# A change to a kernel

A Trainium2 kernel in raw Bass. Each change is traced through the code before it is run; then its result is given, and at the end why.

## The inputs

From the reference program:

~~~python
kernel_name = 'mk_adaln_d1_jaxref_r8_68e664'
_drawn_inputs = setup_inputs
def setup_inputs(seed: int=0):
    np.random.seed(seed)
    _w = jnp.asarray
    def _L0_attn_setup():
        import jax, jax.numpy as jnp
        import numpy as np
        N_HEADS = 16
        HIDDEN = 128
        HEAD_DIM = 64
        BSZ = 4
        SEQ = 128
        SCALE = HEAD_DIM ** (-0.5)
        key = jax.random.key(seed)
        k_x, k_q, k_k, k_v, k_o = jax.random.split(key, 5)
        s = HIDDEN ** (-0.5)
        return {'x': jax.random.normal(k_x, (BSZ, SEQ, HIDDEN), dtype=jnp.float32), 'wq': jax.random.normal(k_q, (N_HEADS * HEAD_DIM, HIDDEN), dtype=jnp.float32) * s, 'wk': jax.random.normal(k_k, (N_HEADS * HEAD_DIM, HIDDEN), dtype=jnp.float32) * s, 'wv': jax.random.normal(k_v, (N_HEADS * HEAD_DIM, HIDDEN), dtype=jnp.float32) * s, 'wo': jax.random.normal(k_o, (HIDDEN, N_HEADS * HEAD_DIM), dtype=jnp.float32) * s}
    _L0_attn_in = _L0_attn_setup()
    def _L0_ffn_setup():
        import jax, jax.numpy as jnp
        import numpy as np
        NUM_EXPERTS = 8
        TOP_K = 2
        ROUTE_SCALE = 1.0
        DIM = 128
        HID = 128
        B, S = (2, 512)
        key = jax.random.key(seed)
        ks = jax.random.split(key, 9)
        sc = 0.05
        return {'x': jax.random.normal(ks[0], (B, S, DIM), dtype=jnp.float32), 'gate_w': jax.random.normal(ks[1], (NUM_EXPERTS, DIM), dtype=jnp.float32) * sc, 'w1': jax.random.normal(ks[2], (NUM_EXPERTS, HID, DIM), dtype=jnp.float32) * sc, 'w2': jax.random.normal(ks[3], (NUM_EXPERTS, DIM, HID), dtype=jnp.float32) * sc, 'w3': jax.random.normal(ks[4], (NUM_EXPERTS, HID, DIM), dtype=jnp.float32) * sc, 'sw1': jax.random.normal(ks[5], (HID, DIM), dtype=jnp.float32) * sc, 'sw2': jax.random.normal(ks[6], (DIM, HID), dtype=jnp.float32) * sc, 'sw3': jax.random.normal(ks[7], (HID, DIM), dtype=jnp.float32) * sc, 'expert_bias': jnp.zeros((NUM_EXPERTS,), dtype=jnp.float32)}
    _L0_ffn_in = _L0_ffn_setup()
    _L0_c = _w((lambda *s: np.random.randn(*s).astype(np.float32) * 0.05)(1, 128))
    _L0_wmod = _w((lambda *s: np.random.randn(*s).astype(np.float32) * 0.05)(128, 6 * 128) * 128 ** (-0.5))
    _d = {'L0_attn_x': _L0_attn_in['x'], 'L0_attn_wq': _L0_attn_in['wq'], 'L0_attn_wk': _L0_attn_in['wk'], 'L0_attn_wv': _L0_attn_in['wv'], 'L0_attn_wo': _L0_attn_in['wo'], 'L0_ffn_gate_w': _L0_ffn_in['gate_w'], 'L0_ffn_w1': _L0_ffn_in['w1'], 'L0_ffn_w2': _L0_ffn_in['w2'], 'L0_ffn_w3': _L0_ffn_in['w3'], 'L0_ffn_sw1': _L0_ffn_in['sw1'], 'L0_ffn_sw2': _L0_ffn_in['sw2'], 'L0_ffn_sw3': _L0_ffn_in['sw3'], 'L0_ffn_expert_bias': _L0_ffn_in['expert_bias'], 'L0_c': _L0_c, 'L0_wmod': _L0_wmod}
    _x0 = _d['L0_attn_x']
    _d['L0_attn_x'] = jax.random.normal(jax.random.fold_in(jax.random.key(seed), 1), (1, 2048, 128), dtype=_x0.dtype)
    del _x0
    return _d
def setup_inputs(seed=0):
    import zlib
    import numpy as np
    out = dict(_drawn_inputs(seed))
    spreads = {'L0_ffn_expert_bias': (0.0, 0.8)}
    factors = {'L0_ffn_gate_w': 6.704,
     'L0_ffn_w1': 5.904,
     'L0_ffn_w2': 5.826,
     'L0_ffn_w3': 5.79,
     'L0_ffn_sw1': 8.0,
     'L0_ffn_sw2': 8.0,
     'L0_ffn_sw3': 8.0}
    for name, (base, spread) in spreads.items():
        noise = np.random.default_rng([zlib.crc32(name.encode()), seed]).standard_normal(out[name].shape)
        drawn = base * np.exp(spread * noise) if base else spread * noise
        out[name] = jnp.asarray(drawn.astype(out[name].dtype))
    for name, factor in factors.items():
        out[name] = (out[name] * factor).astype(out[name].dtype)
    return out
~~~

## The kernel

This version passes the check below. Parts that the changes do not touch are left out, as marked.

~~~python
from contextlib import ExitStack
import concourse.bass as bass
from concourse import mybir
F32 = mybir.dt.float32
F32R = mybir.dt.float32r
ALU = mybir.AluOpType
ACT = mybir.ActivationFunctionType
AX = mybir.AxisListType
P = 128
TOKENS, DIM = 2048, 128
HEADS, HEAD_DIM = 16, 64
BLOCKS = TOKENS // P
CHUNKS = HEADS
POSITIONS = P * CHUNKS
HALF = POSITIONS // 2
BANK = 512
TILES = CHUNKS
PAIRS = TILES // 2
UNITS = 2 * HEADS
EXPERTS, HID = 8, 128
SCALE = HEAD_DIM ** -0.5
EPS = 1e-5
PROBS = 8
PV_BANK, JOB_BANK, PEAK_BANK = 4, 5, 6
# ... lines 25 to 37 stand in the diff
READY_BLOCKS = 12
PROJECTIONS = [("q", 0), ("k", 0), ("k", 1), ("q", 1), ("v", 0), ("v", 1)]
def key_tile(kt):
    return kt // 8, kt % 8 // 2, kt % 2
def chunk_of(kt):
    half, pair, odd = key_tile(kt)
    return half * 8 + pair * 2 + odd
def side_jobs(half, sums=True, project=True, pairs=True, early=True, last_unit=False):
    places = [[] for _ in range(4 * PAIRS)]
    for place, (kind, i) in LONG_JOBS[half].items():
        if sums if kind in ("sum", "out") else pairs if kind == "shift" else project:
            places[place].append((kind, i))
    if pairs:
        for i in range(EARLY_PAIRS, PEAK_PAIRS):
            places[2 * (i - EARLY_PAIRS) + 1].append(("pair", i))
    if early:
        for i in range(EARLY_PAIRS):
            places[2 * (PEAK_PAIRS - EARLY_PAIRS + i) + 1].append(("pair", i))
    if project:
# ... lines 57 to 63 stand in the diff
            places[place].append(job)
    return [places[4 * step:4 * step + 4] for step in range(PAIRS)]
def build(nc, x, wq, wk, wv, wo, gate_w, w1, w2, w3, sw1, sw2, sw3, expert_bias, cond, wmod, out):
    with ExitStack() as ctx:
        def sb(name, shape, dt=F32):
            return ctx.enter_context(nc.sbuf_tensor(name, shape, dt))
        def sem(name):
            return ctx.enter_context(nc.semaphore(name))
# ... lines 72 to 82 left out
        k_hi = sb("k_hi", [P, 2, HALF], F32R)
        k_swap_hi = sb("k_swap_hi", [P, 2, HALF], F32R)
        d_hi = sb("d_hi", [P, 2, HALF], F32R)
# ... lines 86 to 92 stand in the diff
        minus_col = sb("minus_col", [P, 1])
        v_sb = sb("v_sb", [P, 2, CHUNKS * HEAD_DIM])
        probs = sb("probs", [P, PROBS, HALF])
# ... lines 96 to 102 stand in the diff
        ident = sb("ident", [P, P])
        ones = sb("ones", [P, P])
        eps = sb("eps", [P, 1])
# ... lines 106 to 120 left out
        earlier = sb("earlier", [P, EXPERTS, EXPERTS])
        ps = ctx.enter_context(nc.psum_tensor("ps", [P, 8, BANK], F32))
# ... lines 123 to 127 left out
        first_loaded = sem("first_loaded")
        x_loaded, cond_loaded, wmod_loaded = sem("x_loaded"), sem("cond_loaded"), sem("wmod_loaded")
        w_loaded = {n: sem(n + "_loaded") for n in ("wq", "wk", "wv", "wo", "ffn", "small")}
        consts, minus_ready, shifts_zero = sem("consts"), sem("minus_ready"), sem("shifts_zero")
        cond_exp, mod_ready, mod_psum = sem("cond_exp"), sem("mod_ready"), sem("mod_psum")
        ln_step, std_ready = sem("ln_step"), sem("std_ready")
        normed, normed_pool = sem("normed"), sem("normed_pool")
        folded = sem("folded")
        first_turned = sem("first_turned")
        turned = sem("turned")
        kept = sem("kept")
        warm, shift_ln_ready = sem("warm"), sem("shift_ln_ready")
        dve_chain = sem("dve_chain")
        head_copied = sem("head_copied")
        job_full, job_free = sem("job_full"), sem("job_free")
# ... lines 143 to 155 stand in the diff
        PROLOGUE_JOBS = len(PROJECTIONS) + 1
        def jobs_at(t):
            return PROLOGUE_JOBS if isinstance(t, int) and t == 0 else t * (2 * JOBS_PER_HEAD) + (PROLOGUE_JOBS - 1)
        class Job:
            def __init__(self, earlier, bank=JOB_BANK):
                self.earlier, self.full = earlier, earlier + 1
                self.ps = ps[:, bank, :]
        class Tail:
            def __init__(self, n):
                self.n, self.full = n, n + 1
                self.bank = PEAK_BANK + n % 2 if n < TAIL_PAIRED else PEAK_BANK + 1
                self.earlier = n - 1 if n < TAIL_PAIRED else n
# ... lines 168 to 178 stand in the diff
                for half in (0, 1):
                    final_head = last and p == 1
                    plan = side_jobs(half, sums=not (first and p == 0 and half == 0), project=not final_head,
# ... lines 182 to 192 stand in the diff
                                         for s in plan for pl in s for kind, _ in pl)
        LAST_SUM = Job(LAST_JOBS, PEAK_BANK + 1)
        TAIL = [("turn", 0), ("turn", 1), ("turn", 2), ("logits", 0), ("weights", 0), ("weights", 1), ("weights", 2),
# ... lines 196 to 237 left out
        def layernorm_apply(eng, src, dst, blocks):
            for b in blocks:
                eng.tensor_scalar(dst[:, b, :], src[:, b, :], mean_var[:, b, 0:1], rstd[:, b:b + 1],
                                  ALU.subtract, ALU.mult).then_inc(normed, 1)
# ... lines 242 to 264 left out
        weights_ready = sem("weights_ready")
        select_ready = sem("select_ready")
        bcast, bcast_kept = sem("bcast"), sem("bcast_kept")
        weighted_ready = sem("weighted_ready")
        ups, silued, inner_ready, inner_w_ready = sem("ups"), sem("silued"), sem("inner_ready"), sem("inner_w_ready")
        downs, out_ready = sem("downs"), sem("out_ready")
# ... lines 271 to 277 left out
        def spread(pe, m):
# ... lines 279 to 281 left out
            if e == 0:
                pe.wait_ge(tail_free, tail("weights", g).full)
# ... lines 284 to 290 left out
        def keep_spread(act, m):
# ... lines 292 to 298 left out
            act.copy(token_weight[n % 4], ps[:, n % 2, :]).then_inc(bcast_kept, 1)
        def weigh_tokens(pool, m):
# ... lines 301 to 307 left out
            pool.tensor_tensor(weighted[m % 2], hT[:, g * BANK:(g + 1) * BANK], token_weight[n % 4],
                               ALU.mult).then_inc(weighted_ready, 1)
        def ffn_pe(pe, tail_job, project):
# ... lines 311 to 322 left out
            for m in range(ITEMS):
# ... lines 324 to 330 left out
                if m == 0:
                    pe.wait_ge(o_copied, UNITS)
                if m == 1:
                    pe.wait_ge(job_free, LAST_JOBS)
                    pe.wait_ge(mid_ready, HEADS - 1)
# ... lines 336 to 342 stand in the diff
                    tail_job(*LATE_AFTER[m])
            down(ITEMS - 1)
        def gating_act(act, kind, i):
            job = tail(kind, i)
            act.wait_ge(tail_full, job.full)
            cols = slice(i * BANK, (i + 1) * BANK)
# ... lines 349 to 351 left out
            if kind == "logits":
                blocks = gating_blocks(i)
                act.activation(gate_exp[:, blocks[0]:blocks[-1] + 1, :],
                               job.ps[:, 0:len(blocks) * EXPERTS].rearrange("p (b e) -> p b e", e=EXPERTS), ACT.Exp,
                               scale=-1.0).then_inc(tail_free, 1)
            if kind == "weights":
                act.copy(weightT[:, cols], job.ps[0:LOW_ROW + EXPERTS, :]).then_inc(tail_free, 1)
# ... lines 359 to 374 left out
        def gate(dve, link, i):
            dve.wait_ge(tail_free, tail("logits", i).full)
# ... lines 377 to 394 left out
            dve.tensor_tensor(weight_nat[:, at, LOW_ROW:LOW_ROW + EXPERTS], gate_den[:, at], weight_hi[:, at, :],
                              ALU.subtract).then_inc(weights_ready, 1)
        def ffn_dve(dve, link):
# ... lines 398 to 404 left out
            for m in range(ITEMS):
# ... lines 406 to 409 left out
                if e == EXPERTS:
                    dve.tensor_tensor(inner_w[m % 2], silu_sb[m % 2], banks(m)[1], ALU.mult).then_inc(inner_ready, 1)
                    dve.wait_ge(inner_ready, m + 1)
                    dve.engine_nop().then_inc(inner_w_ready, 1)
                else:
                    dve.tensor_tensor(inner[m % 2], silu_sb[m % 2], banks(m)[1], ALU.mult).then_inc(inner_ready, 1)
                    dve.wait_ge(inner_ready, m + 1)
                    dve.tensor_tensor(inner_w[m % 2], inner[m % 2], token_weight[routed(m) % 4],
                                      ALU.mult).then_inc(inner_w_ready, 1)
                if m == LATE_STATS:
                    dve.wait_ge(mid_ready, HEADS)
# ... lines 421 to 429 left out
        def ffn_store(sp):
            for g in range(GROUPS):
                sp.wait_ge(out_ready, g + 1)
                sp.dma_start(out[0, g * BANK:(g + 1) * BANK, :].rearrange("(b p) d -> p b d", p=P),
                             x_out[g % 2].rearrange("p (b d) -> p b d", d=DIM)).then_inc(stored[g % 2], 16)
            for n in (0, 1):
                sp.wait_ge(stored[n], 16 * (GROUPS // 2))
        @block.sync
        def _(sp):
            sp.dma_start(x_in[:, 0, :], x[0, 0:P, :]).then_inc(first_loaded, 16)
            sp.dma_start(wmod_nat[:, 0:768], wmod).then_inc(wmod_loaded, 16)
# ... lines 441 to 444 left out
            sp.dma_start(x_in[:, 1:16, :], x[0, P:2048, :].rearrange("(b p) d -> p b d", p=P)).then_inc(x_loaded, 16)
            sp.dma_start(wv_nat.rearrange("p (b d) -> p b d", d=DIM),
                         wv.rearrange("(b p) d -> p b d", p=P)).then_inc(w_loaded["wv"], 16)
            sp.dma_start(wo_nat, wo.rearrange("h (c d) -> h c d", d=P)).then_inc(w_loaded["wo"], 16)
            sp.dma_start(gate_nat[:, :], gate_w).then_inc(w_loaded["small"], 16)
            sp.dma_start(bias_row[:, :], expert_bias.rearrange("(a e) -> a e", a=1)).then_inc(w_loaded["small"], 16)
            def send_shift(job, target_half):
                sp.wait_ge(job_free, job.full)
# ... lines 453 to 457 left out
            def swap(parity, i, src, dst, signal):
                cols = slice(i * BANK, (i + 1) * BANK)
                for at, to in ((HEAD_DIM, 0), (0, HEAD_DIM)):
                    sp.dma_start(dst[to:to + HEAD_DIM, parity, cols].bitcast(F32),
                                 src[at:at + HEAD_DIM, parity, cols].bitcast(F32)).then_inc(signal, 16)
# ... lines 463 to 471 stand in the diff
            sp.dma_start(w3_nat, w3.rearrange("e f d -> f e d")).then_inc(w_loaded["ffn"], 16)
            sp.dma_start(w2_nat, w2.rearrange("e d f -> d e f")).then_inc(w_loaded["ffn"], 16)
            sp.dma_start(sw1_nat, sw1).then_inc(w_loaded["ffn"], 16)
# ... lines 475 to 482 stand in the diff
                local = 0
                for p, half, head, unit, plan in units(t):
                    for places in plan:
                        for jobs in places:
                            for kind, i in jobs:
# ... lines 488 to 499 stand in the diff
            act.dma_start(cond_c[:, 0:1], cond.rearrange("a d -> d a")).then_inc(cond_loaded, 16)
            act.wait_ge(consts, 4)
# ... lines 502 to 504 left out
            act.activation(cond_c[:, 1:2], cond_c[:, 0:1], ACT.Exp, scale=-1.0).then_inc(cond_exp, 1)
# ... lines 506 to 521 left out
            def side(job, kind, i, parity):
                cols = slice(i * BANK, (i + 1) * BANK)
                if kind in ("q", "k"):
                    act.wait_ge(job_full, job.full)
                    act.copy((q_hi if kind == "q" else k_hi)[:, parity, cols], job.ps).then_inc(hi_ready, 1)
                    if kind == "k":
                        act.copy(k_raw[:, P + i * BANK:P + (i + 1) * BANK], job.ps).then_inc(raw_ready, 1)
# ... lines 529 to 546 stand in the diff
                if (kind, i) == ("pair", 0):
                    for n in range(len(FIRST_SETUP), len(FIRST_SETUP + SECOND_SETUP)):
                        keep_setup(n)
# ... lines 550 to 556 left out
                    act.activation(wo_nat, wo_nat, ACT.Copy, scale=mod[:, 2:3]).then_inc(folded, 1)
                    act.wait_ge(w_loaded["ffn"], 96)
                    act.activation(w2_nat, w2_nat, ACT.Copy, scale=mod[:, 5:6]).then_inc(folded, 1)
                    act.activation(sw2_nat, sw2_nat, ACT.Copy, scale=mod[:, 5:6]).then_inc(folded, 1)
                    act.activation(std[:, 0:1], eps[:, :], ACT.Exp)
                if kind == "pair":
                    for n in setup_after.get(i, []):
                        keep_setup(n)
                if kind == "v" and i == 0:
                    act.wait_ge(kept, len(SETUP))
# ... lines 567 to 576 stand in the diff
                    if half == 0 and not last_head:
                        copy_head(head + 1)
                    for step, places in enumerate(plan):
                        for place, jobs in enumerate(places):
                            if place < 2:
                                kt = 2 * step + place
                                act.wait_ge(scored, unit * TILES + (kt + 1))
                                if not (first and kt < PROBS):
                                    old = kt - PROBS
                                    if kt % 2 == 0:
                                        act.wait_ge(pv_done, unit * PAIRS + (old // 2 + 1))
                                    act.wait_ge(added, unit * (TILES - 1) + (adds(old % TILES)
                                                - (TILES - 1 if old < 0 else 0)))
                                act.activation(probs[:, kt % PROBS, :],
                                               ps[:, 2 * place:2 * place + 2, :].rearrange("p a b -> p (a b)"),
                                               ACT.Exp, scale=SCALE).then_inc(exped, 1)
# ... lines 593 to 611 stand in the diff
            keep_spread(act, 1)
            ffn_act(act)
        @block.gpsimd
        def _(pool):
            pool.memset(ident[:, :], 0.0).then_inc(consts, 1)
            pool.memset(ones[:, :], 1.0).then_inc(consts, 1)
# ... lines 618 to 622 left out
            pool.memset(earlier[:, :, :], 0.0).then_inc(consts, 1)
            pool.wait_ge(consts, 5)
            for e in range(1, EXPERTS):
                pool.memset(earlier[:, e, 0:e], 1.0).then_inc(consts, 1)
            pool.wait_ge(shift_ln_ready, 1)
            for b in range(POOL_FROM, BLOCKS):
                pool.tensor_scalar(x_mid[:, b, :], x_in[:, b, :], mean_var[:, b, 0:1], rstd[:, b:b + 1],
                                   ALU.subtract, ALU.mult).then_inc(normed_pool, 1)
            def add_tile(unit, half, kt):
                pool.wait_ge(exped, unit * TILES + (kt + 1))
                total = acc[:, half, :]
                if kt > 1:
                    pool.wait_ge(added, unit * (TILES - 1) + (kt - 1))
                pool.tensor_tensor(total, total if kt > 1 else probs[:, 0, :], probs[:, kt % PROBS, :],
                                   ALU.add).then_inc(added, 1)
            def body(t):
# ... lines 639 to 645 stand in the diff
        def _(dve):
            links = [0]
            def link(ins):
                links[0] += 1
                ins.then_inc(dve_chain, 1)
                dve.wait_ge(dve_chain, links[0])
# ... lines 652 to 654 left out
            dve.tensor_tensor(cond_c[:, 1:2], cond_c[:, 0:1], cond_c[:, 3:4], ALU.mult).then_inc(mod_psum, 1)
# ... lines 656 to 664 left out
            dve.tensor_scalar(h_head[:, :], ps[:, 4, 0:P], mod[:, 1:2], mod[:, 0:1],
                              ALU.mult, ALU.add).then_inc(head_copied, 1)
            gates = mod[:, 2:6:3]
            link(dve.tensor_scalar(mod_t[:, 0, :], gates, 0.0, None, ALU.is_ge))
            link(dve.tensor_scalar(mod_t[:, 1, :], mod_t[:, 0, :], 2.0, -1.0, ALU.mult, ALU.add))
            link(dve.tensor_tensor(mod_t[:, 2, :], mod_t[:, 1, :], gates, ALU.mult))
            link(dve.tensor_scalar(mod_t[:, 3, :], mod_t[:, 2, :], 0.25, None, ALU.max))
            dve.tensor_tensor(gates, mod_t[:, 3, :], mod_t[:, 1, :], ALU.mult).then_inc(mod_ready, 1)
            dve.wait_ge(consts, 3)
            link(dve.tensor_tensor(minus_col[:, :], ident[:, 0:1], ident[:, HEAD_DIM:HEAD_DIM + 1], ALU.add))
            dve.tensor_scalar(minus[:, :], minus_col[:, 0:1].broadcast_to([P, P]), -1.0, None,
                              ALU.mult).then_inc(minus_ready, 1)
            dve.tensor_scalar(k_raw[:, 0:P], ones[:, :], 0.0, None, ALU.mult)
            dve.tensor_scalar(shifts[:, :, :].rearrange("p a b -> p (a b)"),
                              ones[:, 0:1].broadcast_to([P, 2 * BANK]), 0.0, None, ALU.mult).then_inc(shifts_zero, 1)
            def low_q(job, i, parity, casts):
                cols = slice(i * BANK, (i + 1) * BANK)
                dve.wait_ge(hi_ready, casts)
                dve.tensor_tensor(q_lo[:, parity, cols], job.ps, q_hi[:, parity, cols],
# ... lines 684 to 696 stand in the diff
                                  ALU.max).then_inc(peak_free, 1)
                if i == PEAK_PAIRS - 1:
# ... lines 699 to 701 left out
            def keep_shift(job, target_unit, target_half):
                dve.wait_ge(job_full, job.full)
                if not (isinstance(target_unit, int) and target_unit < 2):
                    dve.wait_ge(shift_ready, target_unit * 32 - 32)
                dve.tensor_copy(shift_sb[:, target_half, :], job.ps[0:8, 0:P]).then_inc(job_free, 1)
            def invert(part, job):
                n = BANK // INVERSES
# ... lines 709 to 721 stand in the diff
                dve.tensor_tensor(x_mid[:, at, :], job.ps[:, 0:DIM][:, None, :], x_in[:, at, :],
                                  ALU.add).then_inc(mid_ready, 1)
            jobs = 0
            for kind, i in PROLOGUE:
                if (kind, i) == ("pair", 0):
# ... lines 727 to 729 left out
                    link(dve.tensor_tensor(shift_ln[:, :], mean_var[:, :, 0], rstd[:, :], ALU.mult))
                    dve.tensor_scalar(shift_ln[:, :], shift_ln[:, :], -1.0, None, ALU.mult).then_inc(shift_ln_ready, 1)
                if kind == "pair":
                    pair(i % PEAK_PAIRS, i, i // PEAK_PAIRS, PEAK_BANK - i % 2 * 2)
                if kind == "q":
                    low_q(Job(jobs, PROLOGUE_BANKS[jobs]), i, 0, PROJECTIONS.index((kind, i)) + 1)
# ... lines 736 to 742 stand in the diff
            def body(t):
                local = 0
                for p, half, head, unit, plan in units(t):
                    last_unit = isinstance(t, int) and t == END_T and p == 1 and half == 1
                    if last_unit:
                        dve.wait_ge(mid_ready, READY_BLOCKS)
                        layernorm_stats(dve, link, x_mid, range(READY_BLOCKS))
                        layernorm_rstd(dve, link, range(READY_BLOCKS), 3)
                        layernorm_apply(dve, x_mid, x_in, range(READY_BLOCKS))
                        make_select(dve)
                        link(dve.memset(weight_nat, 0.0))
                    for places in plan:
                        for jobs in places:
                            for kind, i in jobs:
                                job = Job(jobs_at(t) + local)
                                if kind == "pair":
                                    target = unit + (1 if i >= EARLY_PAIRS else 2)
                                    pair(i, target * PEAK_PAIRS + i, target, PEAK_BANK)
                                if kind == "low q":
                                    low_q(Job(jobs_at(t) + (local - 1)), i, 1 - p,
                                          head * CASTS + (CASTS + PROJECTIONS.index(("q", i)) + 1))
# ... lines 764 to 770 stand in the diff
                                    scale_outputs(Job(jobs_at(t) + (local - 1)), unit, 1 - half)
                                if kind == "out":
                                    add_head(head - 1, job)
                                if kind == "shift":
                                    keep_shift(job, unit + 1, 1 - half)
                                if kind == "logits":
# ... lines 777 to 783 stand in the diff
            add_head(HEADS - 1, LAST_SUM)
            ffn_dve(dve, link)
        @block.tensor
        def _(pe):
# ... lines 788 to 832 left out
                mm = pe.matmul(ps[:, 5, i:i + 1], wmod_nat[:, i * P:(i + 1) * P], cond_c[:, 1:2], start=True, stop=True)
            mm.then_inc(mod_psum, 1)
            turn_weights(2)
            turn_weights(3)
            def side(job, kind, i, heads_copied):
                pe.wait_ge(job_free, job.earlier)
                if kind in ("q", "k"):
                    if kind == "q" and i == 0:
                        pe.wait_ge(head_copied, heads_copied)
                    w = wqT if kind == "q" else wkT
                    for k in range(4):
                        at = i * BANK + k * P
# ... lines 845 to 849 left out
            def pair(i, pairs_earlier, target_head, target_parity, target_half, bank, banks_used=1):
# ... lines 851 to 859 left out
                cols = slice(stretch % 2 * BANK, (stretch % 2 + 1) * BANK)
# ... lines 861 to 865 left out
            def turn_shift(job, target_unit, head_before):
                pe.wait_ge(job_free, job.earlier)
# ... lines 868 to 871 left out
            def tail_job(kind, i):
                job = tail(kind, i)
                if job.n == 0:
                    pe.wait_ge(peak_free, UNITS * PEAK_PAIRS)
                if job.earlier > 0:
                    pe.wait_ge(tail_free, job.earlier)
# ... lines 878 to 892 left out
            def scores(p, half, head, unit, kt):
                slot = 2 * (kt % 2)
                chunks, k, odd = key_tile(kt)
                cols = slice(chunks * BANK + k * P, chunks * BANK + (k + 1) * P)
# ... lines 897 to 901 left out
                if not (first and kt < 2):
                    pe.wait_ge(exped, unit * TILES + (kt - 1))
                if kt == 0 and half == 0:
                    pe.wait_ge(swapped_d, head * D_SWAPS + D_SWAPS)
# ... lines 906 to 914 left out
                if kt < 2:
                    if kt == 0:
                        pe.wait_ge(shift_ready, unit * 32 + 32)
# ... lines 918 to 921 left out
            def weigh(p, unit, kt):
                if kt == 0 and not (isinstance(unit, int) and unit == 0):
                    pe.wait_ge(o_copied, unit)
                pe.wait_ge(exped, unit * TILES + (kt + 1))
# ... lines 926 to 932 left out
            def sum_unit(job, unit_done, half_done):
                pe.wait_ge(job_free, job.earlier)
                pe.wait_ge(added, unit_done * (TILES - 1) + (TILES - 1))
                for b in range(2):
                    at = slice(HEAD_DIM * b, HEAD_DIM * (b + 1))
                    mm = pe.matmul(job.ps[at, :], ones[:, 0:HEAD_DIM], acc[:, half_done, b * BANK:(b + 1) * BANK],
                                   start=True, stop=True, tile_position=(0, HEAD_DIM * b))
# ... lines 940 to 946 stand in the diff
                                       start=(half == 0 and k == 0), stop=(half == 1 and k == 3))
                mm.then_inc(out_full, 1)
            jobs = 0
            for kind, i in PROLOGUE:
# ... lines 951 to 961 left out
                job = Job(jobs, PROLOGUE_BANKS[jobs]) if kind in COUNTED else None
                if kind in ("q", "k", "v"):
                    side(job, kind, i, 1)
                if kind == "shift":
                    turn_shift(job, 0, None)
# ... lines 967 to 973 stand in the diff
            pe.wait_ge(job_free, PROLOGUE_JOBS)
            def body(t):
                local = 0
                for p, half, head, unit, plan in units(t):
                    first = isinstance(t, int) and t == 0 and p == 0 and half == 0
                    for step, places in enumerate(plan):
                        for place, jobs in enumerate(places):
                            if place < 2:
                                scores(p, half, head, unit, 2 * step + place)
                            elif step > 0:
                                weigh(p, unit, 2 * (step - 1) + place - 2)
                            elif not first:
                                weigh(p if half else 1 - p, unit - 1, TILES - 4 + place)
                            for kind, i in jobs:
                                job = Job(jobs_at(t) + local)
                                if kind in ("q", "k", "v"):
                                    side(job, kind, i, head + 2)
                                if kind == "pair" and i >= EARLY_PAIRS:
                                    pair(i, (unit + 1) * PEAK_PAIRS + i, head + half, p if half == 0 else 1 - p,
                                         1 - half, PEAK_BANK)
                                if kind == "pair" and i < EARLY_PAIRS:
                                    pair(i, (unit + 2) * PEAK_PAIRS + i, head + 1, 1 - p, half, PEAK_BANK)
                                if kind == "sum":
                                    sum_unit(job, unit - 1, 1 - half)
                                if kind == "out":
                                    project(head - 1, job)
                                if kind == "shift":
                                    turn_shift(job, unit + 1, head if half == 0 and not first else None)
# ... lines 1002 to 1008 stand in the diff
                tail_job(kind, i)
            spread(pe, 0)
            spread(pe, 1)
            pe.wait_ge(tail_free, TAIL_PAIRED)
            sum_unit(LAST_SUM, UNITS - 1, 1)
# ... lines 1014 to 1017 left out
def kernel(**inputs):
# ... lines 1019 to 1024 left out
    for name in _INS:
        a = _np.ascontiguousarray(inputs[name])
        arrays[f"in_{name}_dram"] = a
        args.append(nc.dram_tensor(f"in_{name}_dram", a.shape, _mybir.dt.from_np(a.dtype), kind="ExternalInput").ap())
    for i, (shape, dtype) in enumerate(_OUTS):
        dt = _mybir.dt.from_np(_np.dtype(dtype))
        args.append(nc.dram_tensor(f"out_{i}_dram", shape, dt, kind="ExternalOutput").ap())
# ... lines 1032 to 1035 left out
~~~

## The check

Each version is built for the chip and then run in the instruction-level simulator with its race detector on. The run must end, and the outputs must be finite and agree with the reference within bounds. A version can fail by a data race, a semaphore race, a deadlock, NaN or inf, wrong values, a read of memory that it has not written, or a refusal by the build. The simulator fills memory that was never written with NaN and refuses most reads of bytes that still belong to an earlier tile.

## Change 1, to the kernel above

~~~diff
--- before.py
+++ after.py
@@ -25,13 +25,18 @@
 PEAK_PAIRS, STRETCHES = 16, 4
 EARLY_PAIRS = 4
 LONG_JOBS = (
-    {3: ("q", 0), 7: ("k", 0), 11: ("k", 1), 14: ("sum", 0), 23: ("out", 0), 25: ("shift", 0)},
-    {3: ("q", 1), 7: ("v", 0), 11: ("v", 1), 14: ("sum", 0), 25: ("shift", 0)},
+    {3: ("q", 0), 6: ("sum", 0), 15: ("k", 0), 19: ("k", 1), 23: ("out", 0), 25: ("shift", 0)},
+    {3: ("q", 1), 7: ("v", 0), 10: ("sum", 0), 23: ("v", 1), 25: ("shift", 0)},
 )
-LOW_PLACES = ({4: ("low q", 0), 8: ("step k", 0), 10: ("low k", 0), 12: ("step k", 1), 16: ("low k", 1)},
-              {4: ("low q", 1)})
+LOW_PLACES = (
+    {4: ("low q", 0), 16: ("step k", 0), 17: ("low k", 0), 20: ("step k", 1), 21: ("low k", 1)},
+    {4: ("low q", 1)},
+)
 INVERSES = 4
-SCALE_PLACES = {14: ("inv", 0), 15: ("inv", 1), 17: ("inv", 2), 18: ("inv", 3), 19: ("scale", 0)}
+SCALE_PLACES = (
+    {7: ("inv", 0), 8: ("inv", 1), 10: ("inv", 2), 11: ("inv", 3), 12: ("scale", 0)},
+    {10: ("inv", 0), 11: ("inv", 1), 14: ("inv", 2), 16: ("inv", 3), 17: ("scale", 0)},
+)
 COUNTED = ("q", "k", "v", "sum", "shift")
 JOBS_PER_HEAD = 10
 LAST_UNIT_JOBS = {8: ("turn", 0), 9: ("turn", 1), 10: ("turn", 2), 11: ("logits", 0)}
@@ -57,7 +62,7 @@
         for place, job in LOW_PLACES[half].items():
             places[place].append(job)
     if sums:
-        for place, job in SCALE_PLACES.items():
+        for place, job in SCALE_PLACES[half].items():
             places[place].append(job)
     if last_unit:
         for place, job in LAST_UNIT_JOBS.items():
@@ -86,7 +91,6 @@
         d_lo = sb("d_lo", [P, 2, HALF], F32R)
         d_swap_hi = sb("d_swap_hi", [P, 2, HALF], F32R)
         d_swap_lo = sb("d_swap_lo", [P, 2, HALF], F32R)
-        d_raw = sb("d_raw", [P, 2, BANK])
         k_raw = sb("k_raw", [P, P + HALF])
         shifts = sb("shifts", [P, 2, BANK], F32R)
         minus = sb("minus", [P, P], F32R)
@@ -96,7 +100,6 @@
         acc = sb("acc", [P, 2, HALF])
         oT = sb("oT", [P, 2, BANK])
         o_raw = sb("o_raw", [P, BANK])
-        inv_sum = sb("inv_sum", [P, BANK])
         w1T = sb("w1T", [P, EXPERTS + 1, HID])
         w3T = sb("w3T", [P, EXPERTS + 1, HID])
         w2T = sb("w2T", [P, EXPERTS + 1, DIM])
@@ -143,13 +146,13 @@
         peak_full, peak_free = sem("peak_full"), sem("peak_free")
         tail_full, tail_free = sem("tail_full"), sem("tail_free")
         hi_ready = sem("hi_ready")
-        raw_ready, d_hi_ready, d_lo_ready = sem("raw_ready"), sem("d_hi_ready"), sem("d_lo_ready")
+        raw_ready, step_ready, d_hi_ready = sem("raw_ready"), sem("step_ready"), sem("d_hi_ready")
         swapped_hi, swapped_d = sem("swapped_hi"), sem("swapped_d")
         peak_ready = sem("peak_ready")
         shift_ready = sem("shift_ready")
         scored, exped, pv_done, o_copied = sem("scored"), sem("exped"), sem("pv_done"), sem("o_copied")
         added = sem("added")
-        part_inverted, scaled = sem("part_inverted"), sem("scaled")
+        part_inverted = sem("part_inverted")
         out_full, mid_ready = sem("out_full"), sem("mid_ready")
         stored = [sem("stored0"), sem("stored1")]
         block = ctx.enter_context(nc.Block())
@@ -168,11 +171,9 @@
                 self.ps = ps[:, self.bank, :]
         def adds(kt):
             return max(1, kt)
-        def pairs_of_heads(eng, body):
-            body(0)
-            with eng.Fori(1, HEADS // 2 - 1) as t:
+        def pairs_of_heads(body):
+            for t in range(HEADS // 2):
                 body(t)
-            body(HEADS // 2 - 1)
         def units(t):
             first, last = (isinstance(t, int) and t == 0), (isinstance(t, int) and t == HEADS // 2 - 1)
             for p in (0, 1):
@@ -182,11 +183,10 @@
                                      pairs=not (final_head and half == 1), early=not final_head,
                                      last_unit=final_head and half == 1)
                     yield p, half, t * 2 + p, t * 4 + (2 * p + half), plan
-        PROLOGUE = PROJECTIONS[:3] + [("pair", i) for i in range(8)] + [("low k", 0), ("low k", 1)] \
-            + PROJECTIONS[3:4] \
+        PROLOGUE = PROJECTIONS[:3] + [("low k", 0), ("low k", 1)] + [("pair", i) for i in range(8)] + PROJECTIONS[3:4] \
             + [("pair", i) for i in range(8, PEAK_PAIRS)] + [("shift", 0)] + PROJECTIONS[4:] \
             + [("pair", i) for i in range(PEAK_PAIRS, PEAK_PAIRS + EARLY_PAIRS)]
-        PROLOGUE_BANKS = (6, 7, 3, 3, 3, 3, 3)
+        PROLOGUE_BANKS = (6, 4, 5, 3, 3, 3, 3)
         CASTS, SWAPS, D_SWAPS = 4, 64, 128
         END_T = HEADS // 2 - 1
         LAST_JOBS = jobs_at(END_T) + sum(kind in COUNTED for _, _, _, _, plan in units(END_T)
@@ -336,7 +336,7 @@
                 pe.matmul(banks(m)[0], w1T[:, e, :], rhs, start=True, stop=True)
                 pe.matmul(banks(m)[1], w3T[:, e, :], rhs, start=True, stop=True).then_inc(ups, 1)
                 if m == 1:
-                    project(HEADS - 1, LAST_SUM)
+                    project(HEADS - 1, Job(LAST_SUM.full, PEAK_BANK + 1))
                 if m >= 1:
                     down(m - 1)
                 if m in LATE_AFTER:
@@ -463,9 +463,11 @@
             def swap_hi(casts, i, parity):
                 sp.wait_ge(hi_ready, casts)
                 swap(parity, i, k_hi, k_swap_hi, swapped_hi)
-            def swap_d(ready, signal, i, parity, src, dst):
-                sp.wait_ge(signal, ready)
-                swap(parity, i, src, dst, swapped_d)
+            def swap_d(steps, job, i, parity):
+                sp.wait_ge(d_hi_ready, steps)
+                swap(parity, i, d_hi, d_swap_hi, swapped_d)
+                sp.wait_ge(job_free, job.full)
+                swap(parity, i, d_lo, d_swap_lo, swapped_d)
             for i in (0, 1):
                 swap_hi(2 + i, i, 0)
             sp.dma_start(w1_nat, w1.rearrange("e f d -> f e d")).then_inc(w_loaded["ffn"], 16)
@@ -475,8 +477,7 @@
             sp.dma_start(sw3_nat, sw3).then_inc(w_loaded["ffn"], 16)
             sp.dma_start(sw2_nat, sw2).then_inc(w_loaded["ffn"], 16)
             for i in (0, 1):
-                swap_d(i + 1, d_hi_ready, i, 0, d_hi, d_swap_hi)
-                swap_d(i + 1, d_lo_ready, i, 0, d_lo, d_swap_lo)
+                swap_d(i + 1, Job(1 + i), i, 0)
             sp.wait_ge(shifts_zero, 1)
             send_shift(Job(4), 0)
             def body(t):
@@ -488,12 +489,11 @@
                                 if kind == "k":
                                     swap_hi(head * CASTS + (CASTS + 2 + i), i, 1 - p)
                                 if kind == "low k":
-                                    swap_d(head * 2 + (3 + i), d_hi_ready, i, 1 - p, d_hi, d_swap_hi)
-                                    swap_d(head * 2 + (3 + i), d_lo_ready, i, 1 - p, d_lo, d_swap_lo)
+                                    swap_d(head * 2 + (3 + i), Job(jobs_at(t) + (local - 1)), i, 1 - p)
                                 if kind == "shift":
                                     send_shift(Job(jobs_at(t) + local), 1 - half)
                                 local += kind in COUNTED
-            pairs_of_heads(sp, body)
+            pairs_of_heads(body)
             ffn_store(sp)
         @block.scalar
         def _(act):
@@ -529,18 +529,19 @@
                 if kind == "v":
                     act.wait_ge(job_full, job.full)
                     act.copy(v_sb[:, parity, cols], job.ps).then_inc(job_free, 1)
-            def round_step(job, i, parity):
-                act.wait_ge(job_free, job.full)
-                act.copy(d_hi[:, parity, i * BANK:(i + 1) * BANK], d_raw[:, i, :]).then_inc(d_hi_ready, 1)
+            def round_step(job, i, parity, steps):
+                act.wait_ge(step_ready, steps)
+                act.copy(d_hi[:, parity, i * BANK:(i + 1) * BANK], job.ps).then_inc(d_hi_ready, 1)
             def copy_head(head):
                 if isinstance(head, int):
                     act.copy(h_head[:, :], hT[:, head * P:(head + 1) * P]).then_inc(head_copied, 1)
                 else:
                     act.copy(h_head[:, :], hT[:, bass.ds(head * P, P)]).then_inc(head_copied, 1)
-            def copy_pv(unit_done):
+            sums = []
+            def copy_pv(unit_done, sum_before):
                 act.wait_ge(pv_done, PAIRS * unit_done)
-                if not (isinstance(unit_done, int) and unit_done == 1):
-                    act.wait_ge(scaled, unit_done - 1)
+                if sum_before is not None:
+                    act.wait_ge(job_free, sum_before)
                 act.copy(o_raw[:, :], ps[:, PV_BANK, :]).then_inc(o_copied, 1)
             jobs = 0
             for kind, i in PROLOGUE:
@@ -567,10 +568,10 @@
                 if kind in COUNTED:
                     side(Job(jobs, PROLOGUE_BANKS[jobs]), kind, i, 0)
                 if kind == "low k":
-                    round_step(Job(1 + i), i, 0)
+                    round_step(Job(1 + i, PROLOGUE_BANKS[1 + i]), i, 0, i + 1)
                 jobs += kind in COUNTED
             def body(t):
-                local, k_jobs = 0, {}
+                local = 0
                 for p, half, head, unit, plan in units(t):
                     first = isinstance(t, int) and t == 0 and p == 0 and half == 0
                     last_head = isinstance(t, int) and t == END_T and p == 1
@@ -593,19 +594,19 @@
                             for kind, i in jobs:
                                 if kind in COUNTED:
                                     side(Job(jobs_at(t) + local), kind, i, 1 - p)
-                                if kind == "k":
-                                    k_jobs[i] = Job(jobs_at(t) + local)
                                 if kind == "low k":
-                                    round_step(k_jobs[i], i, 1 - p)
+                                    round_step(Job(jobs_at(t) + (local - 1)), i, 1 - p, head * 2 + (3 + i))
+                                if kind == "sum":
+                                    sums.append(jobs_at(t) + local + 1)
                                 if kind in ("turn", "logits"):
                                     gating_act(act, kind, i)
                                 local += kind in COUNTED
                         if step == 0 and not first:
-                            copy_pv(unit)
+                            copy_pv(unit, sums[-1] if sums else None)
                         if step == 1 and last_head and half == 1:
                             layernorm_root(act, range(READY_BLOCKS), 3)
-            pairs_of_heads(act, body)
-            copy_pv(UNITS)
+            pairs_of_heads(body)
+            copy_pv(UNITS, sums[-1])
             for kind, i in EPILOGUE:
                 gating_act(act, kind, i)
             keep_spread(act, 0)
@@ -639,7 +640,7 @@
                 for p, half, head, unit, plan in units(t):
                     for kt in range(1, TILES):
                         add_tile(unit, half, kt)
-            pairs_of_heads(pool, body)
+            pairs_of_heads(body)
             for m in range(ITEMS):
                 weigh_tokens(pool, m)
         @block.vector
@@ -684,13 +685,13 @@
                                   ALU.subtract).then_inc(job_free, 1)
             def step_k(job, i, copies):
                 dve.wait_ge(raw_ready, copies)
-                dve.tensor_tensor(d_raw[:, i, :], job.ps, k_raw[:, i * BANK:(i + 1) * BANK],
-                                  ALU.subtract).then_inc(job_free, 1)
-            def low_k(i, parity, steps):
+                dve.tensor_tensor(job.ps, job.ps, k_raw[:, i * BANK:(i + 1) * BANK],
+                                  ALU.subtract).then_inc(step_ready, 1)
+            def low_k(job, i, parity, steps):
                 cols = slice(i * BANK, (i + 1) * BANK)
                 dve.wait_ge(d_hi_ready, steps)
-                dve.tensor_tensor(d_lo[:, parity, cols], d_raw[:, i, :], d_hi[:, parity, cols],
-                                  ALU.subtract).then_inc(d_lo_ready, 1)
+                dve.tensor_tensor(d_lo[:, parity, cols], job.ps, d_hi[:, parity, cols],
+                                  ALU.subtract).then_inc(job_free, 1)
             def pair(i, pairs_earlier, target_unit, bank):
                 dve.wait_ge(peak_full, pairs_earlier + 1)
                 dve.tensor_reduce(peak_parts[:, :, i // STRETCHES, i % STRETCHES], ps[:, bank:bank + 2, :], AX.X,
@@ -709,13 +710,11 @@
                 cols = slice(part * n, (part + 1) * n)
                 if part == 0:
                     dve.wait_ge(job_full, job.full)
-                dve.reciprocal(inv_sum[:, cols], job.ps[:, cols]).then_inc(
-                    job_free if part == INVERSES - 1 else part_inverted, 1)
+                dve.reciprocal(job.ps[:, cols], job.ps[:, cols]).then_inc(part_inverted, 1)
             def scale_outputs(job, unit_done, half_done):
-                dve.wait_ge(part_inverted, unit_done * (INVERSES - 1))
-                dve.wait_ge(job_free, job.full)
+                dve.wait_ge(part_inverted, unit_done * INVERSES)
                 dve.wait_ge(o_copied, unit_done)
-                dve.tensor_tensor(oT[:, half_done, :], o_raw[:, :], inv_sum[:, :], ALU.mult).then_inc(scaled, 1)
+                dve.tensor_tensor(oT[:, half_done, :], o_raw[:, :], job.ps, ALU.mult).then_inc(job_free, 1)
             def add_head(head, job):
                 at = slice(head, head + 1) if isinstance(head, int) else bass.ds(head, 1)
                 dve.wait_ge(out_full, head + 1)
@@ -736,7 +735,7 @@
                 if kind == "k":
                     step_k(Job(jobs, PROLOGUE_BANKS[jobs]), i, i + 1)
                 if kind == "low k":
-                    low_k(i, 0, i + 1)
+                    low_k(Job(1 + i, PROLOGUE_BANKS[1 + i]), i, 0, i + 1)
                 if kind == "shift":
                     keep_shift(Job(jobs, PROLOGUE_BANKS[jobs]), 0, 0)
                 jobs += kind in COUNTED
@@ -764,7 +763,7 @@
                                 if kind == "step k":
                                     step_k(Job(jobs_at(t) + (local - 1)), i, head * 2 + (3 + i))
                                 if kind == "low k":
-                                    low_k(i, 1 - p, head * 2 + (3 + i))
+                                    low_k(Job(jobs_at(t) + (local - 1)), i, 1 - p, head * 2 + (3 + i))
                                 if kind == "inv":
                                     invert(i, Job(jobs_at(t) + (local - 1)))
                                 if kind == "scale":
@@ -777,7 +776,7 @@
                                     dve.wait_ge(consts, 5 + EXPERTS - 1)
                                     gate(dve, link, 0)
                                 local += kind in COUNTED
-            pairs_of_heads(dve, body)
+            pairs_of_heads(body)
             for part in range(INVERSES):
                 invert(part, LAST_SUM)
             scale_outputs(LAST_SUM, UNITS, 1)
@@ -940,7 +939,6 @@
                 mm.then_inc(job_full, 1)
             def project(head, job):
                 pe.wait_ge(job_free, job.earlier)
-                pe.wait_ge(scaled, head * 2 + 2)
                 for half in range(2):
                     for k in range(4):
                         mm = pe.matmul(job.ps[:, 0:DIM], oT[:, half, k * P:(k + 1) * P], wo2[:, 4 * half + k, :],
@@ -967,7 +965,9 @@
                 jobs += kind in COUNTED
                 if kind == "pair":
                     if i == 0:
-                        pe.wait_ge(job_free, 2)
+                        pe.wait_ge(job_free, 1)
+                    if i == 1:
+                        pe.wait_ge(job_free, 3)
                     pair(i % PEAK_PAIRS, i, 0, 0, i // PEAK_PAIRS, PEAK_BANK - i % 2 * 2, 2)
                     for n in setup_after.get(i, []):
                         turn_weights(n)
@@ -1002,7 +1002,7 @@
                                 if kind in ("turn", "logits"):
                                     tail_job(kind, i)
                                 local += kind in COUNTED
-            pairs_of_heads(pe, body)
+            pairs_of_heads(body)
             for kt in (TILES - 2, TILES - 1):
                 weigh(1, UNITS - 1, kt)
             for kind, i in EPILOGUE:
~~~

### Trace

1. The hunks, in order.
   - Tables: `LONG_JOBS`, `LOW_PLACES` and `SCALE_PLACES` move; `SCALE_PLACES` becomes one table per half.
   - `side_jobs` indexes `SCALE_PLACES[half]`.
   - `d_raw` and `inv_sum` are removed (SBUF shrinks).
   - Semaphores: `d_lo_ready` and `scaled` go; `step_ready` arrives.
   - `pairs_of_heads` becomes a Python loop over t = 0..7.
   - `PROLOGUE`: `low k 0`, `low k 1` move directly behind `q 0, k 0, k 1`; `PROLOGUE_BANKS` becomes (6, 4, 5, 3, 3, 3, 3).
   - The last `project` takes `Job(LAST_SUM.full, PEAK_BANK + 1)`.
   - Sync: `swap_d` waits for `d_hi_ready`, then `job_free`.
   - ACT: `round_step` reads `job.ps`; `copy_pv` waits for `job_free` at a recorded sum count.
   - DVE: `step_k` writes `job.ps` in place and signals `step_ready`; `low_k` reads `job.ps` and increments `job_free`; `invert` is in place; `scale_outputs` reads `job.ps` and increments `job_free`.
   - PE: `project` loses its `scaled` wait; pair 0 waits for `job_free` 1, pair 1 for 3.

2. Counting of main-loop jobs. Half 0 counts q, sum, k, k, shift = 5; half 1 counts q, v, sum, v, shift = 5. That is 10, equal to `JOBS_PER_HEAD`. At t = 0 `jobs_at` is 7, and the first unit has no sum, so the body counts 19 and ends at 26 = 1·20 + 6. The counts agree.

3. Do `local - 1` references still name the right job? Half 0: sum at 6, inv at 7, 8, 10, 11, scale at 12, next counted job k 0 at 15. Then step k at 16, low k at 17, k 1 at 19, step 20, low 21, shift at 25. Half 1: v 0 at 7; sum and inv 0 both at 10, the sum first because `LONG_JOBS` is entered first; scale at 17, v 1 at 23. No counted job falls between a job and its last user. This closes.

4. Operand legality. `dve.tensor_tensor(job.ps, job.ps, k_raw[...])` has one PSUM tensor input and an fp32 PSUM output. The Trainium skill's PSUM page allows one PSUM tensor input for a VectorE instruction and 4-byte writes. `low_k` takes `job.ps` with `d_hi` in SBUF; `scale_outputs` takes `o_raw` with `job.ps`; the reciprocal is fp32 in place. All are legal. SBUF use falls by 4 KiB + 2 KiB a partition, so space is no question.

5. `o_raw` reuse. `copy_pv(unit, sums[-1] if sums else None)` at unit 1 has no sum, and no earlier copy exists. At unit 2 the recorded value is the full count of unit 1's sum, whose `job_free` increment is now the scale that reads `o_raw`. Jobs in the body are serial, since each PE job waits for `job.earlier`, so that count covers the scale. This closes.

6. `oT` before `project`. At place 23 of half 0, `pe.wait_ge(job_free, job.earlier)` covers q, sum, k, k of this half, hence the scale at 12. The last project waits for `LAST_SUM.full`, the count after the final scale. Overwriting `oT` later follows `add_head` on DVE, which waits for `out_full`. This closes.

7. Main-loop order for k. PE issues k 0 at 15. ACT copies hi and raw. DVE's `step_k` at 16 signals `step_ready`; ACT's `round_step` at 17 waits for it and signals `d_hi_ready`; DVE's `low_k` at 17 frees the job. PE's k 1 at 19 then waits for that release. DVE has passed low k 0 before it reaches step k 1 at 20, so no cycle forms here.

8. The prologue has a different order: `q 0, k 0, k 1, low k 0, low k 1`. The question is whether k 1 can start while k 0 is still held. PE's line is `job = Job(jobs, PROLOGUE_BANKS[jobs])`, then `side(job, kind, i, 1)`, whose first line is `pe.wait_ge(job_free, job.earlier)`. `Job` sets `self.earlier = earlier` whatever the bank. By hand:
   - q 0: jobs = 0, waits for 0, bank 6. DVE's `low_q` increments `job_free` to 1.
   - k 0: jobs = 1, waits for 1, bank 4. ACT copies `k_hi` and `k_raw`, so `raw_ready` = 1. DVE's `step_k` now increments `step_ready` to 1 and leaves `job_free` at 1.
   - k 1: jobs = 2, waits for `job_free` >= 2.

9. Who brings `job_free` from 1 to 2? Only a release of job 1 comes before job 2 in the count, and that is now `low_k(Job(1 + i, ...), i, 0, i + 1)` with i = 0, whose subtraction carries `.then_inc(job_free, 1)`. On DVE it stands behind `step_k` for k 1, which starts with `dve.wait_ge(raw_ready, copies)`, copies = 2. The second `raw_ready` comes from ACT's `act.copy(k_raw[...], job.ps)` for k 1, behind `act.wait_ge(job_full, job.full)` with full = 3. The third `job_full` comes from PE's k 1, which waits for `job_free` 2. The cycle is PE k 1 → DVE low k 0 → DVE step k 1 → ACT k 1 → PE k 1.

10. Can another increment break it? The remaining printed `job_free` increments belong to v, shift, scale and later low q and low k jobs, all later in these program orders. Even with DVE aside, `low_k` 0 needs `d_hi_ready` >= 1 from ACT's `round_step`, and ACT reaches that only after k 1's copies, so a second cycle passes through ACT.

11. Could unseen lines add to `job_free`? Some PE prologue lines and ACT setup lines are left out, but they do not change here. In the version before, `low_q` and `step_k` gave exactly 1 and 2, and pair 0 waited for 2 to use banks 6 and 7, which hold q 0 and k 0; an extra early increment would have let that pair in too soon. The new `pe.wait_ge(job_free, 3)` before pair 1 also counts one release for each of the three jobs. So 1 is the highest value reached.

12. Anything earlier than the stall? k 0 now writes bank 4, which DVE read for `h_head`; that read precedes `low_q` on DVE and PE's q 0 waits for `head_copied`, so it is ordered. Bank 5's k 1 is never written. No earlier fault appears in the printed lines.

13. Weighing. The body tables, the in-place PSUM use and the replaced waits hold up. The prologue does not: releasing k 0 was moved from `step_k` to `low_k`, while PE still demands that release before k 1, and both DVE and ACT must serve k 1 before low k 0. This is fixed by program order on every schedule. The forecast is that PE, ACT and DVE wait on each other in the prologue for ever.

Verdict before the run: it deadlocks (chance of passing: 4 in 100).

### Result

The version deadlocked.

~~~text
DeadlockException: Deadlock detected!
simulate(): machine quiescent with 52 timeline(s) still parked — deadlock:
  core 0 I-2958: parked on SemWait { wait: SyncWait { sync_type: semaphore, id: 125, ant_name: Some("shift_ln_ready"), wait_mode: sem_ge_imm, wait_value: Some(1), wait_reg: None }, receive_overhead_ns: 35 }
  core 0 I-4510: parked on SemWait { wait: SyncWait { sync_type: semaphore, id: 135, ant_name: Some("raw_ready"), wait_mode: sem_ge_imm, wait_value: Some(2), wait_reg: None }, receive_overhead_ns: 7 }
[cut]
~~~

## Trying a fix

Step 9 names the cycle: I-4510 waiting for `raw_ready` 2 fits `step_k` for k 1, and I-2958 on `shift_ln_ready` 1 is behind it. The message is cut. Putting `low k` 0 before k 1 supplies the release every engine needs.

~~~diff
--- before.py
+++ after.py
@@ -184,5 +184,6 @@
                                      last_unit=final_head and half == 1)
                     yield p, half, t * 2 + p, t * 4 + (2 * p + half), plan
-        PROLOGUE = PROJECTIONS[:3] + [("low k", 0), ("low k", 1)] + [("pair", i) for i in range(8)] + PROJECTIONS[3:4] \
+        PROLOGUE = PROJECTIONS[:2] + [("low k", 0)] + PROJECTIONS[2:3] + [("low k", 1)] \
+            + [("pair", i) for i in range(8)] + PROJECTIONS[3:4] \
             + [("pair", i) for i in range(8, PEAK_PAIRS)] + [("shift", 0)] + PROJECTIONS[4:] \
             + [("pair", i) for i in range(PEAK_PAIRS, PEAK_PAIRS + EARLY_PAIRS)]
~~~

ACT and DVE now reach `low k` 0 after k 0 alone, so `job_free` becomes 2 before k 1 is served, and `low k` 1 brings 3 before pair 1. Job numbers, banks and cast counts stay as they were, because `low k` is not in `COUNTED`. The remaining risk is a fault in the body that the stall hid, or a left-out prologue line tied to position; the printed waits in the body close. Chance of passing: 83 in 100.

The patched version passed the check.

The patched version passed; it was not run on a chip. The run confirms that the body lines and counts hold once the prologue finishes. The patch cures the fault and keeps the change. Of "every engine needs": the wait that held k 1 is the tensor engine's. It gives up overlapping k 1 with `low k` 0, although banks 4 and 5 differ. Loosening the wait in `side` for the prologue's k 1 alone would be another place to mend; in the loop, where all these jobs share `JOB_BANK`, that wait is needed.

## Why change 1 failed

The count that a wait demands must be reachable without the work that the wait itself holds back. That rule comes from the code: each engine's program order against the value of `job_free`. Before the change the tensor engine had the same wait for k 1, but `step_k` of k 0 released the job, and the vector engine reaches that before it needs k 1. A chip would hang as well (not run), because the cycle needs no particular timing.

The trace in hindsight. The forecast of a deadlock was right. Step 9 decided it, on the count fixed in step 8. Step 11 reasoned about left-out lines from the earlier kernel's counts; the stall agrees with its conclusion that no further increment arrives. The first run does not exercise steps 3, 5, 6 and 7, since it stopped in the prologue; the patched version keeps those body lines and passes. No second fault showed.

To carry over. When a change moves a buffer's release to a later instruction, recount every wait that demands that release in each program order, the prologue apart from the loop: here the loop put k 1 after `low k 0`, and the prologue put it before.
